# A change to a kernel

A Trainium2 kernel in Tile for eight cores. Each change is traced through the code before it is run; then its result is given, and at the end why.

## The inputs

From the reference program:

~~~python
kernel_name = 'mk_macaron_d1_jaxref_r8_5de910'
_drawn_inputs = setup_float32
def setup_float32(seed: int=0):
    np.random.seed(seed)
    _w = jnp.asarray
    def _L0_attn_setup():
        import jax, jax.numpy as jnp
        import numpy as np
        BATCH, SEQ, D_MODEL, STATE_DIM = (8, 256, 128, 128)
        def _cayley_circulant_eigenvalues(a_params, n):
            half_n = n // 2
            a_full = jnp.zeros((n,), dtype=a_params.dtype)
            a_full = a_full.at[1:half_n].set(a_params[:half_n - 1])
            a_full = a_full.at[half_n + 1:].set(-a_params[:half_n - 1][::-1])
            omega = jnp.fft.fft(a_full).imag
            w2 = omega * omega
            denom = 1.0 + w2
            return ((1.0 - w2) / denom + 1j * (-2.0 * omega / denom)).astype(jnp.complex64)
        key = jax.random.key(0)
        k1, k2, k3, k4 = jax.random.split(key, 4)
        u = jax.random.normal(k1, (BATCH, SEQ, D_MODEL), dtype=jnp.float32)
        a_params = jax.random.normal(k2, (STATE_DIM // 2,), dtype=jnp.float32) * 0.1
        B_w = jax.random.normal(k3, (STATE_DIM, D_MODEL), dtype=jnp.float32) / np.sqrt(D_MODEL).astype(np.float32)
        C_w = jax.random.normal(k4, (D_MODEL, STATE_DIM), dtype=jnp.float32) / np.sqrt(STATE_DIM).astype(np.float32)
        D = jnp.zeros((D_MODEL,), dtype=jnp.float32)
        return {'u': u, 'a_params': a_params, 'B_w': B_w, 'C_w': C_w, 'D': D}
    _L0_attn_in = _L0_attn_setup()
    def _L0_ffn_setup():
        import jax, jax.numpy as jnp
        import numpy as np
        B, S, D = (4, 256, 128)
        E = 8
        F = 512
        T = B * S
        CAP = 160
        key = jax.random.key(0)
        k1, k2, k3, k4 = jax.random.split(key, 4)
        inputs = jax.random.normal(k1, (B, S, D), dtype=jnp.float32)
        gate_w = jax.random.normal(k2, (D, E), dtype=jnp.float32) / np.sqrt(D)
        w1 = jax.random.normal(k3, (E, D, F), dtype=jnp.float32) / np.sqrt(D)
        w2 = jax.random.normal(k4, (E, F, D), dtype=jnp.float32) / np.sqrt(F)
        return {'inputs': inputs, 'gate_w': gate_w, 'w1': w1, 'w2': w2}
    _L0_ffn_in = _L0_ffn_setup()
    _d = {'L0_attn_u': _L0_attn_in['u'], 'L0_attn_a_params': _L0_attn_in['a_params'], 'L0_attn_B_w': _L0_attn_in['B_w'], 'L0_attn_C_w': _L0_attn_in['C_w'], 'L0_attn_D': _L0_attn_in['D'], 'L0_ffn_gate_w': _L0_ffn_in['gate_w'], 'L0_ffn_w1': _L0_ffn_in['w1'], 'L0_ffn_w2': _L0_ffn_in['w2']}
    _x0 = _d['L0_attn_u']
    _d['L0_attn_u'] = jax.random.normal(jax.random.fold_in(jax.random.key(0), 1), (8, 512, 128), dtype=_x0.dtype)
    del _x0
    return _d
def setup_float32(seed=0):
    import zlib
    import numpy as np
    out = dict(_drawn_inputs(seed))
    spreads = {'L0_attn_D': (0.0, 0.8)}
    factors = {}
    for name, (base, spread) in spreads.items():
        noise = np.random.default_rng([zlib.crc32(name.encode()), seed]).standard_normal(out[name].shape)
        drawn = base * np.exp(spread * noise) if base else spread * noise
        out[name] = jnp.asarray(drawn.astype(out[name].dtype))
    for name, factor in factors.items():
        out[name] = (out[name] * factor).astype(out[name].dtype)
    return out
def setup_inputs():
    return {k: jnp.asarray(v).astype(jnp.bfloat16) for k, v in setup_float32(0).items()}
~~~

## The kernel

This version passes the check below.

~~~python
from contextlib import ExitStack
import ml_dtypes
import numpy as np
import concourse.bass as bass
from concourse import mybir
BF = mybir.dt.bfloat16
F32 = mybir.dt.float32
F16 = mybir.dt.float16
ALU = mybir.AluOpType
AF = mybir.ActivationFunctionType
AX = mybir.AxisListType
CAP = 160
NE = 8
STEP = CAP + 1
def input_shard_spec():
    m = ("core_a", "core_b", "hbm")
    return {
        "L0_attn_u": (m, None, None),
        "L0_ffn_w1": (m, None, None),
        "L0_ffn_w2": (m, None, None),
    }
def _consts():
    i = np.arange(128)
    ident = np.eye(128)
    cen = np.eye(128) - 1.0 / 128
    tri = (i[:, None] <= i[None, :]).astype(np.float64)
    a2 = tri - 1.0
    a2m = a2 + 8192.0 * ident
    identm = -float(STEP) * ident
    slot = np.repeat(np.arange(1, CAP + 1), 2)[None, :].repeat(128, 0)
    swap = np.zeros((128, 128))
    for j in range(64):
        swap[j + 64, j] = -1.0
        swap[j, j + 64] = 1.0
    n = i[:, None]
    k = np.arange(64)[None, :]
    ang = 2 * np.pi * ((n * k) % 128) / 128
    qre = np.cos(ang)
    qim = -np.sin(ang)
    qim[:, 0] = 1.0 - 2.0 * (i % 2)
    q1 = np.concatenate([qre, qim], 1)
    q2 = np.concatenate([qim, -qre], 1)
    pre = 2.0 / 128 * np.cos(ang)
    pre[:, 0] = 1.0 / 128
    pim = -2.0 / 128 * np.sin(ang)
    pim[:, 0] = (1.0 - 2.0 * (i % 2)) / 128
    p1 = np.concatenate([pre, pim], 1)
    p2 = np.concatenate([pim, -pre], 1)
    ssin = np.zeros((128, 128))
    nn = np.arange(1, 64)[:, None]
    s = -2.0 * np.sin(2 * np.pi * ((nn * k) % 128) / 128)
    ssin[0:63, :] = np.concatenate([s, s], 1)
    gs = np.zeros((128, 10))
    for e in range(8):
        gs[:, e] = -STEP * (8 - e) + i + 1
    for g in range(2):
        gs[:, 8 + g] = -STEP * (8 - i // 16) + 129 + 16 * g + i % 16
    w8 = np.tile(8.0 - np.arange(8), 4)[None, :].repeat(128, 0)
    pt = np.zeros((8, 16))
    for r in range(8):
        pt[r, 0] = 8 - r
        pt[r, 8:16] = np.arange(8) < r
    pt = pt.reshape(1, 128).repeat(128, 0)
    fa = np.concatenate([ssin, gs, w8, pt], 1).astype(np.float32).view(ml_dtypes.bfloat16)
    b16 = lambda *x: np.concatenate(x, 1).astype(ml_dtypes.bfloat16)
    bf = np.ascontiguousarray(np.concatenate([b16(ident, cen, a2m, slot), fa, b16(a2, tri, identm, swap)], 1)).view(np.float32)
    fq = np.concatenate([q1, q2, p1, p2], 1).astype(np.float32)
    return bf, fq
class K:
    pass
class Bank:
    def __init__(self):
        self.tile = None
        self.left = 0
        self.first = True
    def f32(self):
        return self.tile[:]
    def bf(self):
        return self.tile[:].bitcast(BF)
class Plan:
    HOP = 0.19
    LOOK = 0.1
    WAIT = 0.5
    SAME = {"V": 0.13, "A": 0.14, "G": 0.1, "P": 0.0, "S": 0.0}
    def __init__(self, avail):
        self.ops = []
        self.avail = dict(avail)
        self.writers, self.readers = {}, {}
    def op(self, eng, dur, fn, r=(), w=(), acc=(), lat=0.0, boost=0.0):
        o = K()
        o.eng, o.fn, o.lat, o.boost = eng, fn, lat, boost
        o.dur = dur if isinstance(dur, dict) else {e: dur for e in eng}
        o.i = len(self.ops)
        o.deps, o.at = set(), 0.0
        for t in tuple(r):
            assert t in self.writers or t in self.avail, t
            o.deps |= set(self.writers.get(t, ()))
            o.at = max(o.at, self.avail.get(t, 0.0))
        for t in w:
            o.deps |= set(self.writers.get(t, ())) | set(self.readers.get(t, ()))
        for t in r:
            self.readers.setdefault(t, []).append(o.i)
        for t in w:
            self.writers.setdefault(t, []).append(o.i)
        for t in acc:
            self.writers.setdefault(t, []).append(o.i)
        o.banks = [t for t in {*r, *w, *acc} if isinstance(t, Bank)]
        for b in o.banks:
            b.left += 1
        self.ops.append(o)
    def run(self, t0, tiles, filler):
        ops = self.ops
        n = len(ops)
        succ = [[] for _ in ops]
        for o in ops:
            for d in o.deps:
                succ[d].append(o.i)
        rank = [0.0] * n
        for o in reversed(ops):
            tail = max((rank[k] for k in succ[o.i]), default=0.0)
            rank[o.i] = min(o.dur.values()) + o.lat + self.HOP + tail + o.boost
        free = {e: t0 for e in "VAGPS"}
        banks = [(t0, t) for t in tiles]
        done = {}
        where = {}
        todo = set(range(n))
        waiting = {o.i: len(o.deps) for o in ops}
        ready = {i for i in todo if not waiting[i]}
        last_pe = t0
        while todo:
            cand = []
            for i in ready:
                o = ops[i]
                fresh = [b for b in o.banks if b.tile is None]
                if len(fresh) > len(banks):
                    continue
                at = o.at
                if fresh:
                    at = max(at, sorted(t for t, _ in banks)[len(fresh) - 1] + self.HOP)
                opts = []
                for e in o.eng:
                    t = max(free[e], at)
                    for d in o.deps:
                        t = max(t, done[d] + (self.SAME[e] if where[d] == e and not ops[d].lat else self.HOP))
                    opts.append((t + o.dur[e], t, e))
                _, t, e = min(opts)
                cand.append((t, -rank[i], i, e))
            assert cand, "out of banks"
            t, _, i, e = min(cand)
            here = sorted((r_, t_, i_) for t_, r_, i_, e_ in cand if e_ == e and t_ < t + self.WAIT)
            _, tj, j = here[0]
            if tj <= t + self.LOOK:
                t, i = tj, j
            else:
                fit = [(r_, t_, i_) for r_, t_, i_ in here if t_ + ops[i_].dur[e] <= tj + 0.08]
                if fit:
                    _, t, i = fit[0]
                elif ops[i].dur[e] > 0.25 + (tj - t):
                    t, i = tj, j
            o = ops[i]
            for b in o.banks:
                if b.tile is None:
                    banks.sort(key=lambda q: q[0])
                    b.tile = banks.pop(0)[1]
            if e == "P":
                filler(t - last_pe)
                last_pe = t + o.dur[e]
            o.fn(e)
            free[e] = t + o.dur[e]
            done[i] = t + o.dur[e] + o.lat
            where[i] = e
            for b in o.banks:
                b.left -= 1
                if not b.left:
                    banks.append((done[i], b.tile))
            todo.discard(i)
            ready.discard(i)
            for k in succ[i]:
                waiting[k] -= 1
                if not waiting[k]:
                    ready.add(k)
def kernel(tc, ins, outs):
    nc = tc.nc
    V, A, G, PE = nc.vector, nc.scalar, nc.gpsimd, nc.tensor
    bfc, fqc = _consts()
    d_bf = nc.inline_tensor(bfc, name="c_bf")
    d_fq = nc.inline_tensor(fqc, name="c_fq")
    out = outs[0]
    with ExitStack() as es:
        pool = es.enter_context(tc.sbuf_pool(name="sb", bufs=1))
        pp = es.enter_context(tc.psum_pool(name="ps", bufs=1))
        def T(shape, dt, name):
            return pool.tile(shape, dt, name=name)
        bank_tiles = [pp.tile([128, 512], F32, name=f"bank{k}") for k in range(8)]
        pfill = bank_tiles.pop()
        B = {}
        for s in (0, 1):
            B["m", s] = T([128, 8, 4], BF, f"mall{s}")
            B["c", s] = T([128, 8, 8], BF, f"call{s}")
            B["ya", s] = T([128, 8, 128], BF, f"ya{s}")
            B["yb", s] = T([128, 2, 128], BF, f"yb{s}")
        B["x", 0] = T([128, 8, 512], BF, "xall0")
        for c in range(4):
            B["x", 1, c] = T([128, 8, 128], BF, f"xall1{c}")
        fin = T([128, 8, 512], BF, "fin")
        cc = es.enter_context(
            tc.collective(
                replica_groups=[list(range(8))],
                shared_outs=[t[:] for t in B.values()] + [fin[:]],
                sems=11,
            )
        )
        es.enter_context(tc.manual_schedule())
        x0 = T([128, 4, 128], BF, "x0")
        cb32 = T([128, bfc.shape[1]], F32, "cb")
        cb = cb32[:].bitcast(BF)
        gate = T([128, 8], BF, "gate")
        ap_ = T([64, 1], BF, "ap_")
        ptt = T([128, 16], F32, "ptt")
        NA = 384 + 2 * CAP
        NB = NA + 2 * 298
        dum = T([128, 512], BF, "dum")
        V.memset(dum[:], 0.0)
        pid = V.partition_id()
        nc.sync.dma_start(out=x0[:], in_=ins["L0_attn_u"][0, :, :].rearrange("(c p) f -> p c f", c=4))
        nc.sync.dma_start(out=gate[:], in_=ins["L0_ffn_gate_w"][:, :])
        nc.scalar.dma_start(out=cb32[:, 0:128], in_=d_bf[:, 0:128])
        nc.scalar.dma_start(out=ap_[:], in_=ins["L0_attn_a_params"][:].rearrange("(p a) -> p a", a=1))
        A.preload_act_table_set("natural_log_exp_and_others")
        nc.sync.dma_start(out=cb32[:, 128:NB // 2], in_=d_bf[:, 128:NB // 2])
        w1r = T([128, 512], BF, "w1r")
        w2 = T([128, 4, 128], BF, "w2")
        bw = T([128, 128], BF, "bw")
        cw = T([128, 128], BF, "cw")
        dv = T([128, 1], BF, "dv")
        fq = T([128, 512], F32, "fq")
        ident, cen, a2m = (cb[:, 128 * q:128 * q + 128] for q in range(3))
        slot = cb[:, 384:NA].rearrange("p (s b) -> p s b", b=2)
        slot1 = slot[:, :, 0]
        a2, tri, identm, swap = (cb[:, NB + 128 * q:NB + 128 * q + 128] for q in range(4))
        fa = cb[:, NA:NB].bitcast(F32)
        ssin = fa[:, 0:128]
        gs = fa[:, 128:138]
        w8 = fa[:, 138:170].rearrange("p (c e) -> p c e", c=4)
        q12, p1, p2 = fq[:, 0:256], fq[:, 256:384], fq[:, 384:512]
        eid8 = ptt[:, 0:1]
        ones = T([128, 128], BF, "ones")
        V.memset(ones[:], 1.0)
        eps = T([128, 1], F32, "eps")
        V.memset(eps[:], 1e-5)
        one = T([128, 1], F32, "one")
        V.memset(one[:], 1.0)
        zero32 = T([128, 32], F32, "zero32")
        V.memset(zero32[:], 0.0)
        E = T([128, 2, 130], F32, "E")
        V.memset(E[:, 0, 0:1], 1.0)
        V.memset(E[:, 1, 0:1], 0.0)
        prefb = T([128, 8], BF, "prefb")
        def fill(n, w=256):
            for _ in range(n):
                PE.matmul(pfill[:, 0:w], lhsT=dum[:, 0:128], rhs=dum[:, 0:w], start=True, stop=True)
        R = Plan({"x0": 2.8, "cb1": 2.8, "gate": 2.7, "fa": 3.4, "ap": 3.4, "cb2": 3.4, "const": 0.5})
        E_ = {"V": V, "A": A, "G": G, "P": PE}
        def v(dur, fn, r=(), w=(), boost=0.0):
            R.op("V", dur, lambda e: fn(), r, w, boost=boost)
        def a(dur, fn, r=(), w=(), boost=0.0):
            R.op("A", dur, lambda e: fn(), r, w, boost=boost)
        def g(dur, fn, r=(), w=(), lat=0.0):
            R.op("G", dur, lambda e: fn(), r, w, lat=lat)
        def p(dur, fn, r=(), w=(), acc=(), boost=0.0):
            R.op("P", dur, lambda e: fn(), r, w, acc, boost=boost)
        def copy(da, dv_, out_, src, r, w):
            R.op("AV", {"A": da, "V": dv_},
                 lambda e: A.copy(out_, src()) if e == "A" else V.tensor_copy(out_, src()), r, w)
        def mm(o, l, r, start=True, stop=True):
            PE.matmul(o, lhsT=l, rhs=r, start=start, stop=stop)
        def send(dur_lat, sem, dst, src, r, w, pat="R p f -> S p R f", **kw):
            def fn():
                inc = cc.remote_dma_broadcast_einops(dst, src, remote_sem=cc.sems[sem], repeat=pat, **kw)
                cc.wait_inc(cc.sems[sem], inc, acquire=[dst])
            g(0.12, fn, r, w, lat=dur_lat)
        ghi = T([128, 8], BF, "ghi")
        glo = T([128, 8], BF, "glo")
        pg = Bank()
        p(0.02, lambda: mm(pg.f32()[:, 0:8], cen, gate[:]), ["cb1", "gate"], [pg])
        v(0.07, lambda: V.tensor_copy(ghi[:], pg.f32()[:, 0:8]), [pg], ["ghi"])
        v(0.08, lambda: V.tensor_tensor(glo[:], pg.f32()[:, 0:8], ghi[:], op=ALU.subtract), [pg, "ghi"], ["glo"])
        v(0.07, lambda: V.tensor_copy(ptt[:], fa[:, bass.ds(pid * 16 + 170, 16)]), ["fa"], ["ptt"])
        v(0.07, lambda: V.tensor_copy(prefb[:], ptt[:, 8:16]), ["ptt"], ["prefb"])
        def late(name, key, dst, src):
            g(0.05, lambda: G.memset(key, 0.0), ["sent0"], ["g" + name])
            R.op("S", 0.42, lambda e: nc.sync.dma_start(out=dst, in_=src), ["g" + name], [name], lat=1.9)
        om = T([128, 6], F32, "om")
        apf = T([64, 1], F32, "apf")
        pom = Bank()
        v(0.07, lambda: V.tensor_copy(apf[:], ap_[:]), ["ap"], ["apf"])
        p(0.1, lambda: mm(pom.f32()[:, 0:1], ssin[0:64, :], apf[:]), ["fa", "apf"], [pom])
        v(0.07, lambda: V.tensor_copy(om[:, 0:1], pom.f32()[:, 0:1]), [pom], ["om0"])
        v(0.07, lambda: V.tensor_tensor(om[:, 1:2], om[:, 0:1], om[:, 0:1], op=ALU.mult), ["om0"], ["om1"])
        v(0.07, lambda: V.tensor_scalar(om[:, 2:3], om[:, 1:2], 1.0, None, op0=ALU.add), ["om1"], ["om2"])
        v(0.07, lambda: V.tensor_scalar(om[:, 4:5], om[:, 1:2], -1.0, 1.0, op0=ALU.mult, op1=ALU.add), ["om1"], ["om4"])
        v(0.08, lambda: V.reciprocal(om[:, 3:4], om[:, 2:3]), ["om2"], ["om3"])
        v(0.07, lambda: V.tensor_tensor(E[:, 0, 1:2], om[:, 4:5], om[:, 3:4], op=ALU.mult), ["om4", "om3"], ["Ec0"])
        v(0.13, lambda: V.tensor_scalar(E[:, 1, 1:2], om[:, 0:1], om[:, 3:4], -2.0, op0=ALU.mult, op1=ALU.mult),
          ["om0", "om3"], ["Es0"])
        def table_level(k):
            w = 1 << k
            cm, sm = E[:, 0, w:w + 1], E[:, 1, w:w + 1]
            t1 = T([128, 2, w], F32, f"et{k}")
            prev = [f"Ec{k}", f"Es{k}"]
            if k < 5:
                d = 0.13 + 0.001 * w
                v(d, lambda: V.tensor_scalar(t1[:], E[:, :, 1:1 + w], cm, None, op0=ALU.mult), prev, [f"et{k}"])
                v(d, lambda: V.scalar_tensor_tensor(E[:, 0, w + 1:w + 1 + w], E[:, 1, 1:1 + w], sm, t1[:, 0, :],
                                                    op0=ALU.mult, op1=ALU.subtract, reverse1=True),
                  prev + [f"et{k}"], [f"Ec{k + 1}"])
                v(d, lambda: V.scalar_tensor_tensor(E[:, 1, w + 1:w + 1 + w], E[:, 0, 1:1 + w], sm, t1[:, 1, :],
                                                    op0=ALU.mult, op1=ALU.add), prev + [f"et{k}"], [f"Es{k + 1}"])
            else:
                t2 = T([128, 2, w], F32, f"eu{k}")
                d = 0.15 + 0.0066 * w
                a(0.15 + w / 500, lambda: A.activation(t1[:], E[:, :, 1:1 + w], AF.Copy, scale=cm), prev, [f"et{k}"])
                g(d, lambda: G.tensor_scalar(t2[:], E[:, :, 1:1 + w], sm, None, op0=ALU.mult), prev, [f"eu{k}"])
                d = 0.1 + 0.0033 * w
                g(d, lambda: G.tensor_tensor(E[:, 0, w + 1:w + 1 + w], t1[:, 0, :], t2[:, 1, :], op=ALU.subtract),
                  [f"et{k}", f"eu{k}"], [f"Ec{k + 1}"])
                g(d, lambda: G.tensor_tensor(E[:, 1, w + 1:w + 1 + w], t1[:, 1, :], t2[:, 0, :], op=ALU.add),
                  [f"et{k}", f"eu{k}"], [f"Es{k + 1}"])
        for k in range(7):
            table_level(k)
        tabT = T([128, 2, 128], BF, "tabT")
        tab = T([128, 256], BF, "tab")
        rot = T([128, 128], F32, "rot")
        r1 = T([128, 128], F32, "r1")
        bc8 = lambda x: x.unsqueeze(2).to_broadcast([128, 4, 8])
        b4 = lambda x: x.unsqueeze(1).to_broadcast([128, 4, 8])
        def route(M):
            s = M.s
            l = lambda: M.pl.f32()[:, 0:32].rearrange("p (c e) -> p c e", c=4)
            for c in range(4):
                def lg(c=c):
                    o = M.pl.f32()[:, 8 * c:8 * c + 8]
                    mm(o, M.tok(c), ghi[:], True, False)
                    mm(o, M.tok(c), glo[:], False, True)
                p(0.12, lg, [M.tokk(c), "ghi", "glo"], [], [M.pl])
            mx = T([128, 4], F32, f"mx{s}")
            eq = T([128, 4, 8], F32, f"eq{s}")
            eqw = T([128, 4, 8], F32, f"eqw{s}")
            me = M.me = T([128, 4], BF, f"me{s}")
            mask = M.mask = T([128, 4, 8], BF, f"mask{s}")
            cnt = T([128, 8], BF, f"cnt{s}")
            v(0.1, lambda: V.tensor_reduce(mx[:], l(), axis=AX.X, op=ALU.max), [M.pl], [f"mx{s}"])
            v(0.1, lambda: V.tensor_tensor(eq[:], l(), bc8(mx[:]), op=ALU.is_equal), [M.pl, f"mx{s}"], [f"eq{s}"])
            v(0.1, lambda: V.tensor_tensor(eqw[:], eq[:], w8, op=ALU.mult), [f"eq{s}", "fa"], [f"eqw{s}"])
            v(0.1, lambda: V.tensor_reduce(me[:], eqw[:], axis=AX.X, op=ALU.max), [f"eqw{s}"], [f"me{s}"])
            send(0.45, 4 * s + 1, B["m", s][:], me[:], [f"me{s}"], [f"mall{s}", f"sent{s}"])
            v(0.1, lambda: V.tensor_tensor(mask[:], w8, bc8(me[:]), op=ALU.is_equal), [f"me{s}"], [f"mask{s}"])
            def count():
                with nc.allow_low_precision("small exact counts"):
                    V.tensor_reduce(cnt[:], mask[:].rearrange("p c e -> p e c"), axis=AX.X, op=ALU.add)
            v(0.1, count, [f"mask{s}"], [f"cnt{s}"])
            send(0.45, 4 * s + 2, B["c", s][:], cnt[:], [f"cnt{s}"], [f"call{s}"])
            pv = Bank()
            toks = [M.fin_tokk(c) for c in range(4)]
            def pvf():
                for c in range(4):
                    mm(pv.f32()[:, 128 * c:128 * c + 128], M.fin_tok(c), cen)
            p(0.28, pvf, toks, [pv])
            pw = M.pl
            if M.fresh:
                pw = Bank()
                def pwf():
                    for c in range(4):
                        o = pw.f32()[:, 8 * c:8 * c + 8]
                        mm(o, M.fin_tok(c), ghi[:], True, False)
                        mm(o, M.fin_tok(c), glo[:], False, True)
                p(0.45, pwf, toks, [pw])
            var = T([128, 4], F32, f"var{s}")
            sq = T([128, 128], F32, f"sq{s}")
            rs = T([128, 4], F32, f"rs{s}")
            for c in range(4):
                a(0.28, lambda c=c: A.activation(sq[:], pv.f32()[:, 128 * c:128 * c + 128], AF.Square,
                                                 accum_out=var[:, c:c + 1]), [pv], [f"var{s}{c}"])
            a(0.19, lambda: A.activation(rs[:], var[:], AF.Ln, scale=1.0 / 128, bias=eps[:]),
              [f"var{s}{c}" for c in range(4)], [f"lnv{s}"])
            a(0.1, lambda: A.activation(rs[:], rs[:], AF.Exp, scale=-0.5), [f"lnv{s}"], [f"rs{s}"])
            lw = lambda: pw.f32()[:, 0:32].rearrange("p (c e) -> p c e", c=4)
            mxw, mk = mx, f"mx{s}"
            if M.fresh:
                mxw, mk = T([128, 4], F32, f"mxw{s}"), f"mxw{s}"
                v(0.1, lambda: V.tensor_reduce(mxw[:], lw(), axis=AX.X, op=ALU.max), [pw], [mk])
            dl = T([128, 4, 8], F32, f"dl{s}")
            w = M.w = T([128, 4], F32, f"w{s}")
            v(0.1, lambda: V.tensor_tensor(dl[:], lw(), bc8(mxw[:]), op=ALU.subtract), [pw, mk], [f"dl{s}"])
            v(0.1, lambda: V.tensor_tensor(dl[:], dl[:], bc8(rs[:]), op=ALU.mult), [f"dl{s}", f"rs{s}"], [f"dm{s}"])
            a(0.12, lambda: A.activation(dl[:], dl[:], AF.Exp), [f"dm{s}"], [f"de{s}"])
            v(0.1, lambda: V.tensor_reduce(w[:], dl[:], axis=AX.X, op=ALU.add), [f"de{s}"], [f"w1{s}"])
            v(0.08, lambda: V.reciprocal(w[:], w[:]), [f"w1{s}"], [f"w2{s}"])
            v(0.08, lambda: V.scalar_tensor_tensor(w[:], w[:], 0.5, rs[:], op0=ALU.mult, op1=ALU.mult),
              [f"w2{s}", f"rs{s}"], [f"w{s}"])
        def expert(M, sizes, na, ng):
            s = M.s
            m = T([128, 32], BF, f"mem{s}")
            cs = T([128, 32], BF, f"cs{s}")
            sl = T([128, 16, 2], BF, f"sl{s}")
            pz = Bank()
            v(0.14, lambda: V.tensor_scalar(m[:], B["m", s][:].rearrange("p r c -> p (r c)"), eid8, None,
                                            op0=ALU.is_equal), [f"mall{s}", "ptt"], [f"m{s}"])
            p(0.03, lambda: mm(pz.f32()[:, 0:32], a2m, m[:], True, False), [f"m{s}", "cb2"], [pz])
            v(0.12, lambda: V.tensor_tensor_scan(cs[:], m[:], zero32[:], 0.0, op0=ALU.add, op1=ALU.add),
              [f"m{s}"], [f"cs{s}"])
            p(0.03, lambda: mm(pz.f32()[:, 0:32], ones[:], cs[:], False, True), [f"cs{s}"], [pz])
            v(0.1, lambda: V.tensor_scalar(sl[:].rearrange("p a b -> p (a b)"), pz.f32()[:, 0:32], -8192.0, None,
                                           op0=ALU.add), [pz], [f"sl{s}"])
            po = Bank()
            po3 = lambda: po.f32()[:, 0:32].rearrange("p (c e) -> p c e", c=4)
            def own_pos():
                mm(po3(), a2, M.mask[:], True, False)
                for c in range(4):
                    mm(po3()[:, c:, :], ones[:], M.mask[:, c, :].unsqueeze(1).to_broadcast([128, 4 - c, 8]), False, False)
                for r in range(7):
                    mm(po3(), prefb[:, r:r + 1].to_broadcast([128, 128]), b4(B["c", s][:, r, :]), False, r == 6)
            p(0.4, own_pos, [f"mask{s}", f"call{s}", "cb3", "prefb"], [po])
            t8 = T([128, 4, 8], BF, f"t8{s}")
            gr = T([128, 4], BF, f"gr{s}")
            v(0.11, lambda: V.scalar_tensor_tensor(t8[:], po3(), float(STEP), M.mask[:], op0=ALU.min, op1=ALU.mult),
              [po, f"mask{s}"], [f"t8{s}"])
            def red():
                with nc.allow_low_precision("exact integers"):
                    V.tensor_reduce(gr[:], t8[:], axis=AX.X, op=ALU.add)
            v(0.1, red, [f"t8{s}"], [f"gr{s}"])
            pb = Bank()
            def pbf():
                for c in range(4):
                    o = pb.f32()[:, 128 * c:128 * c + 128]
                    mm(o, M.me[:, c:c + 1].to_broadcast([128, 128]), identm, True, False)
                    mm(o, gr[:, c:c + 1].to_broadcast([128, 128]), ident, False, True)
            p(0.53, pbf, [f"gr{s}", f"me{s}", "cb3"], [pb])
            gb = T([128, 512], F16, f"gb{s}")
            copy(0.48, 0.6, gb[:], lambda: pb.f32(), [pb], [f"gb{s}"])
            st = M.st = [T([128, 512], BF, f"st{s}_{k}") for k in range(10)]
            std = T([128, 512], BF, f"std{s}")
            def stf(e, k):
                if e == "V":
                    V.tensor_scalar(st[k][:], gb[:], gs[:, k:k + 1], None, op0=ALU.is_equal)
                else:
                    A.activation(std[:], gb[:], AF.Square, scale=-1.0, bias=gs[:, k:k + 1])
                    A.activation(st[k][:], std[:], AF.Relu, scale=-1.0, bias=one[:])
            for k in range(10):
                R.op("AV", {"A": 1.1, "V": 0.263}, lambda e, k=k: stf(e, k), [f"gb{s}", "fa"], [f"st{s}{k}"],
                     boost=0.22 * (9 - k))
            px = Bank()
            q = [0]
            def gather(t, g0, n, key, span):
                def fn():
                    for jj in span:
                        j = 2 * g0 + jj
                        mm(px.f32()[:, 0:CAP], M.chunk(j // 4, j % 4), t[:, jj // 2, :, jj % 2], q[0] == 0, q[0] == 31)
                        q[0] += 1
                p(0.083 * len(span), fn, [key, f"xall{s}"], [], [px])
            g0 = 0
            for i, n in enumerate(sizes):
                t = T([128, n, CAP, 2], BF, f"oh{s}_{i}")
                v(0.065 + 0.168 * n, lambda t=t, g0=g0, n=n: V.tensor_tensor(
                    t[:], slot.unsqueeze(1).to_broadcast([128, n, CAP, 2]),
                    sl[:, g0:g0 + n, :].unsqueeze(2).to_broadcast([128, n, CAP, 2]), op=ALU.is_equal),
                  [f"sl{s}", "cb2"], [f"oh{s}{i}"], boost=0.6 * (len(sizes) - i))
                gather(t, g0, n, f"oh{s}{i}", range(2 * n))
                g0 += n
            for i in range(na):
                t = T([128, 1, CAP, 2], BF, f"oha{s}_{i}")
                d2 = T([128, 1, CAP, 2], BF, f"d2{s}_{i}")
                for j in range(2):
                    a(0.32, lambda j=j, d2=d2, g0=g0: A.activation(d2[:, 0, :, j], slot1, AF.Square, scale=-1.0,
                                                                  bias=sl[:, g0, j:j + 1]),
                      [f"sl{s}", "cb2"], [f"d2{s}{i}{j}"])
                for j in range(2):
                    a(0.32, lambda j=j, d2=d2, t=t: A.activation(t[:, 0, :, j], d2[:, 0, :, j], AF.Relu, scale=-1.0,
                                                                 bias=one[:]), [f"d2{s}{i}{j}"], [f"oha{s}{i}{j}"])
                    gather(t, g0, 1, f"oha{s}{i}{j}", [j])
                g0 += 1
            for i in range(ng):
                t = T([128, 1, CAP, 2], BF, f"ohg{s}_{i}")
                slf = T([128, 2], F32, f"slf{s}_{i}")
                g(0.13, lambda slf=slf, g0=g0: G.tensor_copy(slf[:], sl[:, g0, :]), [f"sl{s}"], [f"slf{s}{i}"])
                for j in range(2):
                    g(0.66, lambda j=j, t=t, slf=slf: G.tensor_scalar(t[:, 0, :, j], slot1, slf[:, j:j + 1], None,
                                                                      op0=ALU.is_equal),
                      [f"slf{s}{i}"], [f"ohg{s}{i}{j}"])
                    gather(t, g0, 1, f"ohg{s}{i}{j}", [j])
                g0 += 1
            assert g0 == 16
            xe = T([128, CAP], BF, f"xe{s}")
            copy(0.185, 0.23, xe[:], lambda: px.f32()[:, 0:CAP], [px], [f"xe{s}"])
            h = T([128, 4, CAP], BF, f"h{s}")
            for half in range(2):
                ph = Bank()
                def hf(half=half, ph=ph):
                    for b in range(2):
                        mm(ph.f32()[:, b * CAP:(b + 1) * CAP], w1c[:, :, 2 * half + b], xe[:])
                def relu(e, half=half, ph=ph):
                    src = ph.f32()[:, 0:2 * CAP].rearrange("p (b s) -> p b s", b=2)
                    if e == "A":
                        A.activation(h[:, 2 * half:2 * half + 2, :], src, AF.Relu)
                    else:
                        V.tensor_scalar(h[:, 2 * half:2 * half + 2, :], src, 0.0, None, op0=ALU.max)
                p(0.17, hf, [f"xe{s}", "w1c"], [ph])
                R.op("AV", {"A": 0.32, "V": 0.4}, relu, [ph], [f"h{s}{half}"])
            y1 = T([128, 128], BF, f"y1{s}")
            y2 = T([32, 128], BF, f"y2{s}")
            py, py2 = Bank(), Bank()
            for half in range(2):
                def yf(half=half):
                    for f in (2 * half, 2 * half + 1):
                        mm(py.f32()[:, 0:128], h[:, f, 0:128], w2[:, f, :], f == 0, f == 3)
                p(0.13, yf, [f"h{s}{half}", "w2"], [py], boost=0.5)
            for half in range(2):
                def yf2(half=half):
                    for f in (2 * half, 2 * half + 1):
                        mm(py2.f32()[0:32, 0:128], h[:, f, 128:160], w2[:, f, :], f == 0, f == 3)
                p(0.13, yf2, [f"h{s}{half}", "w2"], [py2])
            copy(0.16, 0.2, y1[:], lambda: py.f32()[:, 0:128], [py], [f"y1{s}"])
            copy(0.16, 0.2, y2[:], lambda: py2.f32()[0:32, 0:128], [py2], [f"y2{s}"])
            send(1.15, 4 * s + 3, B["ya", s][:], y1[:], [f"y1{s}"], [f"ya{s}"])
            send(1.0, 9 + s, B["yb", s][:], y2[:], [f"y2{s}"], [f"yb{s}"], pat="R (g p) f -> S (R p) g f",
                 sizes={"p": 16})
        def combine(M, c, pc):
            s = M.s
            def fn():
                for k in range(10):
                    rhs = B["ya", s][:, k, :] if k < 8 else B["yb", s][:, k - 8, :]
                    mm(pc.f32()[:, 0:128], M.st_tok(k, c), rhs, k == 0, k == 9)
            p(0.66, fn, [f"st{s}{k}" for k in range(10)] + [f"ya{s}", f"yb{s}"], [pc])
        M0 = K()
        M0.s, M0.fresh = 0, False
        send(3.4, 0, B["x", 0][:], x0[:].rearrange("p c d -> p (c d)"), ["x0"], ["xall0"])
        xT0 = T([128, 4, 128], BF, "xT0")
        M0.tok = M0.fin_tok = lambda c: xT0[:, c, :]
        M0.tokk = M0.fin_tokk = lambda c: f"xT0{c // 2}"
        M0.chunk = lambda r, c: B["x", 0][:, r, 128 * c:128 * c + 128]
        M0.st_tok = lambda k, c: M0.st[k][:, 128 * c:128 * c + 128]
        M0.pl = Bank()
        for half in range(2):
            q = Bank()
            def tf(half=half, q=q):
                for c in range(2):
                    PE.transpose(q.bf()[:, 128 * c:128 * c + 128], x0[:, 2 * half + c, :], ident)
            p(0.22, tf, ["x0", "cb1"], [q])
            copy(0.26, 0.2, xT0[:, 2 * half:2 * half + 2, :],
                 lambda q=q: q.bf()[:, 0:256].rearrange("p (c n) -> p c n", c=2), [q], [f"xT0{half}"])
        route(M0)
        late("cb3", cb32[0:1, NB // 2:NB // 2 + 1], cb32[:, NB // 2:], d_bf[:, NB // 2:])
        late("w1r", w1r[0:1, 0:1], w1r[:], ins["L0_ffn_w1"][0, :, :])
        late("bw", bw[0:1, 0:1], bw[:], ins["L0_attn_B_w"][:, :])
        late("dv", dv[0:1, :], dv[:], ins["L0_attn_D"][:].rearrange("(p a) -> p a", a=1))
        late("cw", cw[0:1, 0:1], cw[:], ins["L0_attn_C_w"][:, :])
        late("fq", fq[0:1, 0:1], fq[:], d_fq[:, :])
        late("w2", w2[0:1, 0, 0:1], w2[:], ins["L0_ffn_w2"][0, :, :].rearrange("(p a) d -> p a d", a=4))
        w1c = T([128, 128, 4], BF, "w1c")
        pw1 = Bank()
        p(0.27, lambda: mm(pw1.f32(), cen, w1r[:]), ["w1r", "cb1"], [pw1])
        copy(0.48, 0.6, w1c[:].rearrange("p b a -> p (b a)"), lambda: pw1.f32(), [pw1], ["w1c"])
        a(0.31, lambda: A.copy(tabT[:], E[:, :, 0:128]), [f"E{x}{k}" for x in "cs" for k in range(8)], ["tabT"])
        pt_ = Bank()
        def ttf():
            for h in range(2):
                PE.transpose(pt_.bf()[:, 128 * h:128 * h + 128], tabT[:, h, :], ident)
        p(0.13, ttf, ["tabT"], [pt_])
        copy(0.26, 0.25, tab[:], lambda: pt_.bf()[:, 0:256], [pt_], ["tab"])
        a(0.3, lambda: A.activation(r1[:], ident, AF.Copy, scale=E[:, 0, 128:129]), ["Ec7"], ["r1"])
        v(0.26, lambda: V.scalar_tensor_tensor(rot[:], swap, E[:, 1, 128:129], r1[:], op0=ALU.mult, op1=ALU.add),
          ["Es7", "r1", "cb3"], ["rot"])
        bsum = T([128, 1], F32, "bsum")
        bcp = T([128, 128], F32, "bcp")
        bc = T([128, 128], F32, "bc")
        a(0.3, lambda: A.activation(bcp[:], bw[:], AF.Copy, scale=-1.0 / 128, accum_out=bsum[:]), ["bw"], ["bsum"])
        a(0.3, lambda: A.activation(bc[:], bw[:], AF.Identity, bias=bsum[:]), ["bsum"], ["bc"])
        dd = T([128, 128], BF, "dd")
        dvf = T([128, 1], F32, "dvf")
        g(0.13, lambda: G.tensor_copy(dvf[:], dv[:]), ["dv"], ["dvf"])
        a(0.3, lambda: A.activation(dd[:], ident, AF.Copy, scale=dvf[:]), ["dvf"], ["dd"])
        pcw = Bank()
        cwT = T([128, 128], F32, "cwT")
        p(0.07, lambda: PE.transpose(pcw.bf()[:, 0:128], cw[:], ident), ["cw"], [pcw])
        copy(0.16, 0.2, cwT[:], lambda: pcw.bf()[:, 0:128], [pcw], ["cwT"])
        pm = Bank()
        vrhs = T([128, 384], BF, "vrhs")
        p(0.55, lambda: mm(pm.f32()[:, 0:256], bc[:], q12), ["bc", "fq"], [], [pm])
        p(0.07, lambda: mm(pm.f32()[:, 256:384], cen, dd[:]), ["dd"], [], [pm])
        copy(0.37, 0.45, vrhs[:], lambda: pm.f32()[:, 0:384], [pm], ["vrhs"])
        pn = Bank()
        m12 = T([128, 2, 128], BF, "m12")
        def m12f():
            mm(pn.f32()[:, 0:128], p1, cwT[:])
            mm(pn.f32()[:, 128:256], p2, cwT[:])
        p(0.55, m12f, ["cwT", "fq"], [pn])
        copy(0.27, 0.33, m12[:].rearrange("p a b -> p (a b)"), lambda: pn.f32()[:, 0:256], [pn], ["m12"])
        expert(M0, (1, 2, 3, 3, 3, 3), 1, 0)
        x1 = [T([128, 128], BF, f"x1_{c}") for c in range(4)]
        x2 = [T([128, 128], BF, f"x2_{c}") for c in range(4)]
        xT1 = T([128, 512], BF, "xT1")
        M1 = K()
        M1.s, M1.fresh = 1, True
        M1.tok = lambda c: xT1[:, 128 * c:128 * c + 128]
        M1.tokk = lambda c: f"xT1{c}"
        xs = xT1[:].rearrange("d (p c) -> d p c", c=4)
        M1.fin_tok = lambda c: xs[:, :, c]
        M1.fin_tokk = lambda c: f"xT1{c}"
        M1.chunk = lambda r, c: B["x", 1, c][:, r, :]
        M1.st_tok = lambda k, c: M1.st[k][:].rearrange("q (p c) -> q p c", c=4)[:, :, c]
        M1.pl = Bank()
        stt = T([128, 4, 6], F32, "bst")
        mv = T([128, 4, 2], F32, "mv")
        rs = T([128, 4], F32, "rss")
        xTs = [T([128, 128], BF, f"xTs{c}") for c in range(4)]
        pr = [T([128, 256], BF, f"prod{c}") for c in range(4)]
        pdc = [T([128, 128], BF, f"pdc{c}") for c in range(4)]
        gl = T([128, 4], F32, "gl")
        car = T([128, 4], F32, "car")
        hh = [T([128, 2, 128], BF, f"hh{c}") for c in range(4)]
        V.memset(car[:, 0:1], 0.0)
        incs = []
        def block(c):
            pc, q, pv, pG, py, q2 = (Bank() for _ in range(6))
            combine(M0, c, pc)
            v(0.27, lambda: V.scalar_tensor_tensor(x1[c][:], pc.f32()[:, 0:128], M0.w[:, c:c + 1], x0[:, c, :],
                                                   op0=ALU.mult, op1=ALU.add), [pc, "w0", "x0"], [f"x1{c}"])
            v(0.2, lambda: V.bn_stats(stt[:, c, :], x1[c][:]), [f"x1{c}"], [f"bn{c}"])
            v(0.08, lambda: V.bn_aggr(mv[:, c, :], stt[:, c, :]), [f"bn{c}"], [f"mv{c}"])
            a(0.19, lambda: A.activation(rs[:, c:c + 1], mv[:, c, 1:2], AF.Ln, bias=eps[:]), [f"mv{c}"], [f"ln{c}"])
            a(0.1, lambda: A.activation(rs[:, c:c + 1], rs[:, c:c + 1], AF.Exp, scale=-0.5), [f"ln{c}"], [f"rss{c}"])
            p(0.07, lambda: PE.transpose(q.bf()[:, 0:128], x1[c][:], ident), [f"x1{c}"], [q])
            copy(0.16, 0.13, xTs[c][:], lambda: q.bf()[:, 0:128], [q], [f"xTs{c}"])
            p(0.2, lambda: mm(pv.f32()[:, 0:384], xTs[c][:], vrhs[:]), [f"xTs{c}", "vrhs"], [pv])
            v(0.4, lambda: V.scalar_tensor_tensor(pr[c][:], pv.f32()[:, 0:256], rs[:, c:c + 1], tab[:],
                                                  op0=ALU.mult, op1=ALU.mult), [pv, f"rss{c}", "tab"], [f"pr{c}"])
            a(0.25, lambda: A.activation(pdc[c][:], pv.f32()[:, 256:384], AF.Copy, scale=rs[:, c:c + 1]),
              [pv, f"rss{c}"], [f"pdc{c}"])
            def trif():
                for h in range(2):
                    mm(pG.f32()[:, 0:128], pr[c][:, 128 * h:128 * h + 128], tri, h == 0, h == 1)
            p(0.13, trif, [f"pr{c}", "cb3"], [f"tri{c}"], [pG])
            if c:
                p(0.1, lambda: mm(pG.f32()[:, 128:129], rot[:], gl[:, c - 1:c]), [f"gl{c - 1}", "rot"], [], [pG])
                v(0.07, lambda: V.tensor_copy(car[:, c:c + 1], pG.f32()[:, 128:129]), [pG], [f"car{c}"])
            if c < 3:
                v(0.07, lambda: V.tensor_tensor(gl[:, c:c + 1], pG.f32()[:, 127:128], car[:, c:c + 1], op=ALU.add),
                  [pG] + ([f"car{c}"] if c else ["const"]), [f"gl{c}"])
            v(0.4, lambda: V.scalar_tensor_tensor(
                hh[c][:], pG.f32()[:, 0:128].unsqueeze(1).to_broadcast([128, 2, 128]), car[:, c:c + 1], tabT[:],
                op0=ALU.add, op1=ALU.mult), [pG, "tabT"] + ([f"car{c}"] if c else ["const"]), [f"hh{c}"])
            p(0.07, lambda: mm(py.f32()[:, 0:128], ident, x1[c][:], True, False), [f"x1{c}", f"tri{c}"], [py])
            p(0.07, lambda: mm(py.f32()[:, 0:128], ident, pdc[c][:], False, False), [f"pdc{c}"], [py])
            def yf():
                for h in range(2):
                    mm(py.f32()[:, 0:128], hh[c][:, h, :], m12[:, h, :], False, h == 1)
            p(0.13, yf, [f"hh{c}", "m12"], [py])
            copy(0.16, 0.2, x2[c][:], lambda: py.f32()[:, 0:128], [py], [f"x2{c}"])
            def bx():
                incs.append(cc.remote_dma_broadcast_einops(
                    B["x", 1, c][:], x2[c][:], remote_sem=cc.sems[4], repeat="R p f -> S p R f"))
                if len(incs) == 4:
                    cc.wait_inc(cc.sems[4], sum(incs), acquire=[B["x", 1, k][:] for k in range(4)])
            R.op("G", 0.12, lambda e: bx(), [f"x2{c}"], acc=["xall1"], lat=1.6)
            if c < 3:
                p(0.07, lambda: PE.transpose(q2.bf()[:, 0:128], x2[c][:], ident), [f"x2{c}"], [q2])
                copy(0.16, 0.13, xT1[:, 128 * c:128 * c + 128], lambda: q2.bf()[:, 0:128], [q2], [f"xT1{c}"])
            else:
                p(0.07, lambda: mm(q2.f32()[:, 0:128], ident, xTs[c][:], True, False), [f"xTs{c}", f"tri{c}"], [q2])
                p(0.07, lambda: mm(q2.f32()[:, 0:128], pdc[c][:], ident, False, False), [f"pdc{c}"], [q2])
                def yft():
                    for h in range(2):
                        mm(q2.f32()[:, 0:128], m12[:, h, :], hh[c][:, h, :], False, h == 1)
                p(0.13, yft, [f"hh{c}", "m12"], [q2], boost=0.5)
                copy(0.16, 0.2, xT1[:, 128 * c:128 * c + 128], lambda: q2.f32()[:, 0:128], [q2], [f"xT1{c}"])
        for c in range(4):
            block(c)
        route(M1)
        pxf = Bank()
        xf = T([128, 4, 128], BF, "xf")
        def xff():
            for c in range(4):
                mm(pxf.f32()[:, 128 * c:128 * c + 128], M1.fin_tok(c), ident)
        p(0.27, xff, [f"xT1{c}" for c in range(4)], [pxf])
        a(0.48, lambda: A.copy(xf[:].rearrange("p c d -> p (c d)"), pxf.f32()), [pxf], ["xf"])
        expert(M1, (1, 2, 3, 3, 2, 2), 2, 1)
        x3 = T([128, 4, 128], BF, "x3")
        for c in range(4):
            pc = Bank()
            combine(M1, c, pc)
            v(0.27, lambda c=c, pc=pc: V.scalar_tensor_tensor(
                x3[:, c, :], pc.f32()[:, 0:128], M1.w[:, c:c + 1], xf[:, c, :], op0=ALU.mult, op1=ALU.add),
              [pc, "w1", "xf"], [f"x3{c}"])
        send(3.4, 8, fin[:], x3[:].rearrange("p c d -> p (c d)"), [f"x3{c}" for c in range(4)], ["fin"])
        R.op("S", 0.4, lambda e: nc.sync.dma_start(out=out.rearrange("r (p c) f -> p r (c f)", c=4), in_=fin[:]),
             ["fin"], ["out"], lat=5.0)
        fill(10)
        def filler(gap):
            if gap > 0.8:
                fill(int((gap - 0.25) / 0.14))
            elif gap > 0.18:
                fill(int((gap - 0.06) / 0.072), 128)
        R.run(2.8, bank_tiles, filler)
~~~

## The check

Each version is built for the chip and then run in the instruction-level simulator with its race detector on. The run must end, and the outputs must be finite and agree with the reference within bounds. A version can fail by a data race, a semaphore race, a deadlock, NaN or inf, wrong values, a read of memory that it has not written, or a refusal by the build. The simulator fills memory that was never written with NaN and refuses most reads of bytes that still belong to an earlier tile. Tile gives a tile its slot at its first write; tiles of one tag take their slots in the order in which the code first writes them, while other ready work may be reordered; a deadlock over slots is found when the kernel is built.

## Change 1, to the kernel above

~~~diff
--- before.py
+++ after.py
@@ -3,6 +3,7 @@
 import numpy as np
 import concourse.bass as bass
 from concourse import mybir
+from concourse.libnrt import PhysicalAddress, get_dma_mask_from_physical, logical_to_physical_core_id
 BF = mybir.dt.bfloat16
 F32 = mybir.dt.float32
 F16 = mybir.dt.float16
@@ -202,15 +203,16 @@
         B["x", 0] = T([128, 8, 512], BF, "xall0")
         for c in range(4):
             B["x", 1, c] = T([128, 8, 128], BF, f"xall1{c}")
-        fin = T([128, 8, 512], BF, "fin")
+        fin = [T([128, 8, 256], BF, f"fin{h}") for h in range(2)]
         cc = es.enter_context(
             tc.collective(
                 replica_groups=[list(range(8))],
-                shared_outs=[t[:] for t in B.values()] + [fin[:]],
-                sems=11,
+                shared_outs=[t[:] for t in B.values()] + [t[:] for t in fin],
+                sems=12,
             )
         )
-        es.enter_context(tc.manual_schedule())
+        ms = es.enter_context(ExitStack())
+        ms.enter_context(tc.manual_schedule())
         x0 = T([128, 4, 128], BF, "x0")
         cb32 = T([128, bfc.shape[1]], F32, "cb")
         cb = cb32[:].bitcast(BF)
@@ -684,16 +686,13 @@
         p(0.27, xff, [f"xT1{c}" for c in range(4)], [pxf])
         a(0.48, lambda: A.copy(xf[:].rearrange("p c d -> p (c d)"), pxf.f32()), [pxf], ["xf"])
         expert(M1, (1, 2, 3, 3, 2, 2), 2, 1)
-        x3 = T([128, 4, 128], BF, "x3")
+        x3 = [T([128, 2, 128], BF, f"x3{h}") for h in range(2)]
         for c in range(4):
             pc = Bank()
             combine(M1, c, pc)
             v(0.27, lambda c=c, pc=pc: V.scalar_tensor_tensor(
-                x3[:, c, :], pc.f32()[:, 0:128], M1.w[:, c:c + 1], xf[:, c, :], op0=ALU.mult, op1=ALU.add),
+                x3[c // 2][:, c % 2, :], pc.f32()[:, 0:128], M1.w[:, c:c + 1], xf[:, c, :], op0=ALU.mult, op1=ALU.add),
               [pc, "w1", "xf"], [f"x3{c}"])
-        send(3.4, 8, fin[:], x3[:].rearrange("p c d -> p (c d)"), [f"x3{c}" for c in range(4)], ["fin"])
-        R.op("S", 0.4, lambda e: nc.sync.dma_start(out=out.rearrange("r (p c) f -> p r (c f)", c=4), in_=fin[:]),
-             ["fin"], ["out"], lat=5.0)
         fill(10)
         def filler(gap):
             if gap > 0.8:
@@ -701,3 +700,22 @@
             elif gap > 0.18:
                 fill(int((gap - 0.06) / 0.072), 128)
         R.run(2.8, bank_tiles, filler)
+        ms.close()
+        sem_of = (8, 11)
+        for arm in tc.SwitchCoreId([mybir.EngineType.Pool], n=256):
+            rank = arm.logical % 8
+            slot_of = arm.node_id_4 & 1
+            first = arm.logical - rank
+            phys = [logical_to_physical_core_id(first + r, slot_of, trn_type="TRN2") for r in range(8)]
+            masks = [get_dma_mask_from_physical(q, phys[0]) for q in phys]
+            to = PhysicalAddress.from_phys(phys[0])
+            for h in range(2):
+                sem = cc.sems[sem_of[h]]
+                cc.remote_dma(fin[h][:, rank, :], x3[h][:].rearrange("p c d -> p (c d)"), remote_sem=sem,
+                              pid=to.pnc, routing_id=to.rid, dma_engine_mask=masks[rank])
+            if rank == 0:
+                for h in range(2):
+                    cc.wait_inc(cc.sems[sem_of[h]], sum(bin(m).count("1") for m in masks), acquire=[fin[h][:]])
+        dst = out.rearrange("r (p c) f -> p r (c f)", c=4)
+        for h in range(2):
+            nc.sync.dma_start(out=dst[:, :, 256 * h:256 * h + 256], in_=fin[h][:])
~~~

### Trace

1. The diff, in order.
 - Import: three address helpers.
 - `fin` [128, 8, 512] becomes two tiles `fin[h]` [128, 8, 256]. `shared_outs` lists both, and `sems` goes from 11 to 12.
 - `manual_schedule()` moves into an inner stack `ms`.
 - `x3` [128, 4, 128] becomes two tiles [128, 2, 128]. The combine writes `x3[c // 2][:, c % 2, :]`.
 - The broadcast of `x3` on semaphore 8 and the planned output DMA leave the plan.
 - After `R.run`, `ms.close()`, a `SwitchCoreId` on Pool with `remote_dma`, a wait under `rank == 0`, and two output DMAs on the sync queue.

2. Space. Old `fin` is 8 × 512 × 2 = 8192 bytes per partition, and the new pair is 2 × 4096 = 8192. Old `x3` is 1024 bytes, and the new pair is 2 × 512. The sum does not grow.

3. Semaphore indices. `route` uses 4s+1 and 4s+2, so 1, 2, 5 and 6. `expert` uses 4s+3 and 9+s, so 3, 7, 9 and 10. The gather of x uses 0 and 4. `sem_of = (8, 11)`: 8 is free because the `send(3.4, 8, ...)` line is gone, and 11 is the new last index of `sems=12`. Neither is shared with another stream.

4. Do the combine writes land where they are read? c=0 writes `x3[0][:, 0, :]`, c=1 `x3[0][:, 1, :]`, c=2 `x3[1][:, 0, :]` and c=3 `x3[1][:, 1, :]`. Each is [128, 128], the shape of `xf[:, c, :]`. All four blocks are written, and the operands keep their memories and dtypes. The plan keys `x30` to `x33` now have no reader. That is legal, since `run` works until `todo` is empty, so the writes are still issued.

5. Layout of the result. `fin[h][:, rank, :]` is [128, 256], and `x3[h]` viewed as `p (c d)` is [128, 256]. The destination `dst` is `p r (c f)` with c=4 and f=128, so columns `256 * h` to `256 * h + 256` are c=2h and 2h+1. For h=0 that is c=0 and 1, for h=1 c=2 and 3. This matches step 4, and token order is still `(p c)`.

6. Is `x3` ordered before the sends? `ms.close()` ends the manual schedule after `R.run`. The reads of `x3[h]` in `remote_dma` are ordinary tile reads of Vector writes, and Tile tracks read-after-write and supplies the semaphores. The inner stack was entered on `es`, after `cc`, so closing it early leaves `cc` open. A second close of an emptied `ExitStack` does nothing.

7. Can two senders hit the same bytes? Rank 0 sends to slot 0, rank 3 to slot 3 and rank 7 to slot 7, each in both halves. The slots of `fin` are disjoint, and no earlier line writes or reads `fin`. No write conflict arises in rank 0's memory.

8. The count on rank 0. Every rank addresses `to`, derived from `phys[0]`, with `dma_engine_mask=masks[rank]`. The wait asks for the sum over all eight masks of their bit counts. If each engine in a mask posts one increment, all eight sends are needed to meet it, rank 0's own included. The Trainium skill says that participating engines each post their own increment and only the full count means that the data has landed. It does not give the mask helper's values. A partial set cannot meet the sum, and half 0 and half 1 do not share a semaphore. That suspicion closes on `sum(bin(m).count("1") for m in masks)`.

9. Does the switch cover the cores? `n=256` gives arms 0 to 255, `rank = arm.logical % 8`, and `first = arm.logical - rank`. For logical 5, rank is 5 and first is 0; for logical 255, rank is 7 and first is 248. The printed lines show no out-of-range index.

10. Which waits went with the removed block? The old `send` ran on every core: a broadcast `S p R f`, then `cc.wait_inc(..., acquire=[dst])` on every core. So all eight cores received all eight rows of `fin`, and all eight wrote complete outputs. The new send has one target, rank 0, and the new wait stands under `if rank == 0`.

11. What fills `fin` on rank 1? Writers of `fin[h]` in the new code: only `cc.remote_dma(fin[h][:, rank, :], ...)`. Its destination core is `to.pnc`, that of `phys[0]`, for every rank. Rank 1's own arm also sends to rank 0. No memset, local copy or other receive names `fin`. On ranks 1 to 7 both halves, 8192 bytes per partition, are therefore never written.

12. Are they read there? The last loop, `nc.sync.dma_start(out=dst[...], in_=fin[h][:])`, stands outside the switch and outside `if rank == 0`. It runs on every core. On ranks 1 to 7 it copies never-written bytes to `out`, and the simulator fills such memory with NaN. It does not belong to an earlier tile, since `fin` holds its own space, so the refusal for stale tiles is not the likely message.

13. Could this be harmless? Only if the outputs of ranks 1 to 7 are ignored. The printed code has no output shard declaration, and the passing version gave every core the whole result. Whether the check reads only the first core's copy is not in the printed lines. The narrow gather to rank 0 suggests that it may.

14. On rank 0 the output DMA follows the Pool wait, whose `acquire` names `fin[h]`, so Tile orders the sync read after it. No wait on other ranks can hang, because none is issued there.

15. Weighing. Addresses, layout, counts and ordering hold on rank 0. The fault certain on every schedule is that seven cores copy unwritten `fin` into `out`. It is forecast to show as NaN in the output. The read of unwritten memory is its cause and the nearest other label. A pass remains possible if only rank 0's output counts, in which case the riskiest access is rank 0's read of `fin[h]`, closed by the `wait_inc` with `acquire=[fin[h][:]]`.

Verdict before the run: it produces NaN or inf (chance of passing: 40 in 100).

### Result

The version read memory that it had not written, or went out of bounds.

~~~text
concourse.bass_interp.WorkerFailure: Worker process crashed during simulation: 2 (exit code 1), 3 (exit code 1), 4 (exit code 1), 5 (exit code 1), 6 (exit code 1), 7 (exit code 1), 8 (exit code 1)
Worker 2 raised RuntimeError: Attempt to read data for sbuf tensor fin0_121 (id: 19) accessed memory that's uninitialized
(The other workers' errors are in this exception's `raised`, and on stderr.)
~~~

## Trying a fix

Steps 11 and 12 found it: `fin0_121` is `fin[0]`, which only rank 0 receives, and the unguarded output loop reads it everywhere. Workers 2 to 8 are likely ranks 1 to 7. The output DMA belongs in the `rank == 0` arm, on Pool, the only engine that the switch names.

~~~diff
--- before.py
+++ after.py
@@ -717,5 +717,5 @@
                 for h in range(2):
                     cc.wait_inc(cc.sems[sem_of[h]], sum(bin(m).count("1") for m in masks), acquire=[fin[h][:]])
-        dst = out.rearrange("r (p c) f -> p r (c f)", c=4)
-        for h in range(2):
-            nc.sync.dma_start(out=dst[:, :, 256 * h:256 * h + 256], in_=fin[h][:])
+                dst = out.rearrange("r (p c) f -> p r (c f)", c=4)
+                for h in range(2):
+                    G.dma_start(out=dst[:, :, 256 * h:256 * h + 256], in_=fin[h][:])
~~~

Only a core that receives all eight rows now reads `fin[h]`, and its Pool DMA waits for the count announced in the same arm. Space and semaphore totals are unchanged. The main risk is that ranks 1 to 7 leave `out` unwritten, which fails if the check reads their copies. A smaller one is that the mask sums or the DMA inside a switch arm hide a second fault. The narrow gather makes a check of rank 0 alone the likelier case. Chance of passing: 77 in 100.

The patched version passed the check.

The run confirms that the unguarded read was the fault and that a Pool DMA inside the arm builds and passes; the patched version was not run on a chip. The patch cures the fault and keeps the gather to rank 0. It gives up the sync queue for the output, and ranks 1 to 7 leave `out` unwritten. That this passed suggests, without proving it, that only rank 0's copy is compared.

## Why change 1 failed

The rule, from the message and the check's own text: the simulator refuses a `dma_start`'s read of SBUF bytes that were never written, on the core that makes the read. Before the change, `send(3.4, 8, fin[:], ...)` broadcast every core's rows to every core, and its `acquire` made each core's output DMA wait for them.

On a chip (not run) ranks 1 to 7 of the failing version would copy whatever bytes `fin` held into their `out`. Rank 0's copy is filled either way, so if only that copy is compared, as the pass suggests, likely only the checker objects.

The trace in hindsight. Steps 11 and 12 reached the cause. The predicted form was wrong. Step 15's "forecast to show as NaN in the output" is false: the simulator refused worker 2's read itself, so that read put nothing into `out`; six more workers crashed, their errors not printed. Step 12's "it copies never-written bytes to `out`" fails for the same reason.

Step 14's "the output DMA follows the Pool wait" is false: `cc.wait_inc` by default executes nothing on Pool; rank 0's later read of the acquired buffer waits for the count. Its "none is issued there" gives a wrong reason too: a read after the join waits for the largest count over the arms, and the join pads the other arms up to it. In the patched version the read stands inside the arm and waits for that arm's count.

Step 8 rested on a guess about the mask helper, step 9 on one about the arms. Step 13's doubt is likely settled: the patched version writes no `out` on seven ranks and passes. Its condition, that the outputs of ranks 1 to 7 are ignored, is needed but is not enough under the check. Step 15's "A pass remains possible if only rank 0's output counts" is false: the read is refused on the core that makes it, whether or not its output is compared.

To carry over. When a broadcast is replaced by sends to fewer cores, check every read of the receive buffer on every core that runs it, and name the writer of the bytes read there.
